# A change to a kernel

A Trainium2 kernel in Tile. Each change is traced through the code before it is run; then its result is given, and at the end why.

## The inputs

From the reference program:

~~~python
kernel_name = 'mk_decoder_preln_d4_seqx_r8_fec6e7'
~~~

The reference program's inputs, by name, type and shape:

~~~text
x: float32 [8, 256, 128]
ctx_1024: float32 [8, 512, 128]
mask_SxS2_bf1: bool [256, 512]
mask_BxS2_ik0: int32 [8, 512]
L0_attn_w_qkv: float32 [128, 3072]
L0_attn_w_out: float32 [1024, 128]
L0_attn_b_out: float32 [128]
L0_xattn_Wq: float32 [128, 128]
L0_xattn_bq: float32 [128]
L0_xattn_Wk: float32 [128, 128]
L0_xattn_bk: float32 [128]
L0_xattn_Wv: float32 [128, 128]
L0_xattn_bv: float32 [128]
L0_xattn_Wo: float32 [128, 128]
L0_xattn_bo: float32 [128]
L0_ffn_gate_w: float32 [8, 128]
L0_ffn_w13_weight: float32 [8, 512, 128]
L0_ffn_w2_weight: float32 [8, 128, 256]
L1_attn_Wq: float32 [128, 128]
L1_attn_bq: float32 [128]
L1_attn_Wk: float32 [128, 128]
L1_attn_bk: float32 [128]
L1_attn_Wv: float32 [128, 128]
L1_attn_bv: float32 [128]
L1_xattn_Wq: float32 [128, 128]
L1_xattn_bq: float32 [128]
L1_xattn_Wk: float32 [128, 128]
L1_xattn_bk: float32 [128]
L1_xattn_Wv: float32 [128, 128]
L1_xattn_bv: float32 [128]
L1_ffn_W_r: float32 [128, 128]
L1_ffn_W_k: float32 [128, 128]
L1_ffn_W_v: float32 [128, 128]
L1_ffn_mu_r: float32 [128]
L1_ffn_mu_k: float32 [128]
L2_attn_W_qkv: float32 [128, 384]
L2_attn_b_qkv: float32 [384]
L2_attn_W_proj: float32 [128, 128]
L2_attn_b_proj: float32 [128]
L2_xattn_Wq: float32 [128, 128]
L2_xattn_bq: float32 [128]
L2_xattn_Wk: float32 [128, 128]
L2_xattn_bk: float32 [128]
L2_xattn_Wv: float32 [128, 128]
L2_xattn_bv: float32 [128]
L2_xattn_Wo: float32 [128, 128]
L2_xattn_bo: float32 [128]
L2_ffn_clip_x: float32 [1]
L2_ffn_clip_down: float32 [1]
L2_ffn_w_gate: float32 [352, 128]
L2_ffn_w_up: float32 [352, 128]
L2_ffn_w_down: float32 [128, 352]
L3_attn_W_q: float32 [128, 128]
L3_attn_b_q: float32 [128]
L3_attn_W_k: float32 [128, 128]
L3_attn_b_k: float32 [128]
L3_attn_W_v: float32 [128, 128]
L3_attn_b_v: float32 [128]
L3_attn_W_o: float32 [128, 128]
L3_attn_b_o: float32 [128]
L3_xattn_Wq: float32 [128, 128]
L3_xattn_Wk: float32 [128, 128]
L3_xattn_Wv: float32 [128, 128]
L3_xattn_Wo: float32 [128, 128]
L3_xattn_Wg: float32 [128, 128]
L3_xattn_bg: float32 [128]
L3_ffn_qweights: int32 [6, 128, 128]
L3_ffn_scales: float32 [6, 128, 8]
L3_ffn_biases: float32 [6, 128]
L3_ffn_lora_a: float32 [6, 32, 128]
L3_ffn_lora_b: float32 [6, 128, 32]
L3_ffn_ln_gamma: float32 [3, 128]
L3_ffn_ln_beta: float32 [3, 128]
~~~

## The kernel

This version passes the check below. Parts that the changes do not touch are left out, as marked.

~~~python
import math
from contextlib import ExitStack
from types import SimpleNamespace
import numpy as np
import concourse.bass as bass
import concourse.tile as tile
from concourse import bass_isa, mybir
from concourse._compat import with_exitstack
from concourse.masks import make_identity
F32 = mybir.dt.float32
BF16 = mybir.dt.bfloat16
F32R = mybir.dt.float32r
I32 = mybir.dt.int32
U8 = mybir.dt.uint8
AF = mybir.ActivationFunctionType
ALU = mybir.AluOpType
AX = mybir.AxisListType
PSUM = bass.MemoryType.PSUM
P = 128
B, S, SK, D = 8, 256, 512, 128
H, DH = 16, 8
NT = B * S // P
NEG = -1.0e30
VW = DH + 1
TOP = 96
FLOOR = -1.0e20
ROUND = 12582912.0
EPS = 1e-5
ALL = (
    "L0_attn", "L0_xattn", "L0_ffn", "L1_attn", "L1_xattn", "L1_ffn",
    "L2_attn", "L2_xattn", "L2_ffn", "L3_attn", "L3_xattn", "L3_ffn",
)
OFFS = (0, 1, 2, 4, 8, 16, 32, 64, 128)
def _heads(w):
    return w.reshape(-1, 8, 2, DH).transpose(0, 2, 3, 1).reshape(-1, P)
def _col(v):
    return v.reshape(-1, 1)
def _chunks(w, n):
    out = np.zeros((n * P, w.shape[1]), np.float32)
    out[: w.shape[0]] = w
    return out.reshape(n, P, -1).transpose(1, 0, 2).reshape(P, -1)
def _rope_tables():
    ar = np.arange(0, DH, 2, dtype=np.float32)
    theta = (np.float32(1.0) / (np.power(np.float32(10000.0), ar) / np.float32(DH))).astype(np.float32)
    at = (np.arange(B, dtype=np.float32)[:, None] * theta[None, :]).astype(np.float32)
    cos, sin = np.cos(at), np.sin(at)
    one = np.concatenate([cos, cos, -sin, sin], -1).astype(np.float32)
    return np.broadcast_to(one.reshape(1, -1), (P, B * 16))
def _before(n):
    return np.broadcast_to(np.tril(np.ones((n, n), np.float32), -1).reshape(1, -1), (P, n * n))
def _fenwick():
    seen = np.arange(P)[:, None] >= np.array(OFFS)[None, :]
    return np.where(seen, 0.0, NEG).astype(np.float32)
def _weights(a):
    def mha(wq, wk, wv, wo, bq, bk):
        return {
            "wq": _heads(wq), "wk": _heads(wk), "wv": wv, "wo": wo,
            "bq": _heads(bq.reshape(1, -1)).T, "bk": _heads(bk.reshape(1, -1)).T,
        }
# ... lines 60 to 92 left out
    }
    w["L2_attn"] = {"wqkv": g("L2_attn_W_qkv"), "wo": g("L2_attn_W_proj"), "fenwick": _fenwick()}
    p = "L2_ffn_"
    w["L2_ffn"] = {
# ... lines 97 to 100 left out
    p = "L3_ffn_"
    fill = lambda m: np.concatenate([m.reshape(32, -1), np.zeros((96, m.size // 32), np.float32)], 0)
    w["L3_ffn"] = {
        "scales": g(p + "scales").transpose(1, 0, 2).reshape(P, -1),
        "bias": g(p + "biases").T,
        "la": fill(g(p + "lora_a").transpose(1, 0, 2)),
        "lb": fill(g(p + "lora_b").transpose(2, 0, 1)),
        "gamma": g(p + "ln_gamma").T, "beta": g(p + "ln_beta").T,
    }
# ... lines 110 to 114 left out
    w["L1_xattn"]["bv"] = wide(g("L1_xattn_bv"))
    w["L2_attn"]["b"], w["L2_attn"]["bo"] = wide(g("L2_attn_b_qkv")), wide(g("L2_attn_b_proj"))
    for p in ("L0_xattn", "L2_xattn"):
        w[p]["bv"], w[p]["bo"] = _col(g(p + "_bv")), wide(g(p + "_bo"))
# ... lines 119 to 139 left out
def _norm(E, b, engine=None):
    nc = E.nc
    st = E.ln.tile([P, 2, 6], F32, name="ln_st")
    mv = E.ln.tile([P, 2, 2], F32, name="ln_mv")
# ... lines 144 to 146 left out
    rstd = E.ln.tile([P, 2], F32, name="ln_rstd")
    nc.gpsimd.tensor_scalar(rstd, mv[:, :, 1], EPS, None, ALU.add)
    nc.gpsimd.tensor_tensor(rstd, rstd, E.neg_half[:, :2], ALU.pow)
    z = E.ln.tile([P, 2, D], F32, name="ln_z")
# ... lines 151 to 155 left out
def _normed(E, b, z, psum, turn_over=None):
    ps = psum.tile([P, 2, D], F32, tag="g", name="ln_ps")
    for q in range(2):
        if turn_over:
            turn_over(ps[:, q, :], z[:, q, :])
        else:
            E.nc.tensor.transpose(ps[:, q, :], z[:, q, :], E.ident)
    E.nc.scalar.copy(E.xt(b), ps.rearrange("p q t -> p (q t)"))
def _layer_norm(E, b, psum):
    _normed(E, b, _norm(E, b), psum)
def _pipeline(n, first, second, lag=1):
    for i in range(n + lag):
        if i < n:
            first(i)
        if i >= lag:
            second(i - lag)
def _l0_attn(E, ctx):
    nc, W = E.nc, E.w("L0_attn")
    wk = ctx.enter_context(E.tc.tile_pool(name="la", bufs=2))
    one = ctx.enter_context(E.tc.tile_pool(name="la1", bufs=1))
    pw = ctx.enter_context(E.tc.tile_pool(name="la_pw", bufs=2, space=PSUM))
    pg = ctx.enter_context(E.tc.tile_pool(name="la_pg", bufs=3, space=PSUM))
    scale = 64 ** -0.5
    cts = []
    for i in range(2):
        ct = one.tile([P, 8, P], F32, name=f"la_ct{i}")
        nc.gpsimd.memset(ct, 0.0)
        cts.append(ct)
    st = {}
    fills = E.heads.fills()
    def softmaxes(b):
        next(fills, lambda: None)()
        E.pre_add(b, W("bo"))
        qs = wk.tile([P, 2, 16, 64], F32, name="la_q")
        for q in range(2):
            ps = pw.tile([P, 16, 64], F32, tag="w", name="la_qps")
# ... lines 192 to 194 left out
                    flat[:, n * 512 : n * 512 + 512], E.xt(b)[:, q * P : q * P + P],
                    W("wq")[:, n * 512 : n * 512 + 512], start=True, stop=True,
                )
            mx = wk.tile([P, 16], F32, name="la_mx")
            nc.vector.tensor_reduce(mx, ps, AX.X, ALU.max)
            e = qs[:, q, :, :]
            nc.vector.tensor_tensor(e, ps, mx.unsqueeze(2).to_broadcast([P, 16, 64]), ALU.subtract)
            nc.scalar.activation(e, e, AF.Exp, scale=scale)
            sm = wk.tile([P, 16], F32, name="la_sm")
            nc.vector.tensor_reduce(sm, e, AX.X, ALU.add)
            nc.vector.reciprocal(sm, sm)
            nc.gpsimd.tensor_tensor(e, e, sm.unsqueeze(2).to_broadcast([P, 16, 64]), ALU.mult)
        ek = wk.tile([P, 8, S], F32, name="la_ek")
        sums = wk.tile([P, 8], F32, name="la_sums")
        nmx = wk.tile([P, 8], F32, name="la_nmx")
        for c2 in range(4):
            ps = pg.tile([P, 2, S], F32, tag="g", name="la_kps")
            for j in range(2):
                c = 2 * c2 + j
                nc.tensor.matmul(ps[:, j, :], W("wk")[:, c * P : c * P + P], E.xt(b), start=True, stop=True)
            nc.vector.tensor_reduce(nmx[:, 2 * c2 : 2 * c2 + 2], ps, AX.X, ALU.max, negate=True)
            for j in range(2):
                c = 2 * c2 + j
                nc.scalar.activation(
                    ek[:, c, :], ps[:, j, :], AF.Exp, bias=nmx[:, c : c + 1], accum_out=sums[:, c : c + 1]
                )
        nc.vector.reciprocal(sums, sums)
        st[b] = qs, ek, sums
    def combine(b):
        qs, ek, sums = st.pop(b)
        ks = one.tile([P, 2, 8, P], F32, name="la_k")
        for q in range(2):
            for h in range(2):
                ps = pg.tile([P, 4, P], F32, tag="g", name="la_tps")
                for c in range(4):
                    nc.tensor.transpose(ps[:, c, :], ek[:, 4 * h + c, q * P : q * P + P], E.ident)
                if h:
                    nc.scalar.copy(ks[:, q, 4 * h : 4 * h + 4, :], ps)
                else:
                    nc.vector.tensor_copy(ks[:, q, 4 * h : 4 * h + 4, :], ps)
        ct = cts[b % 2]
        qf = qs.rearrange("p q (c h) d -> p q c (h d)", h=2)
        ps = pw.tile([P, 8, P], F32, tag="w", name="la_cps")
        for c in range(8):
            for q in range(2):
                nc.tensor.matmul(ps[:, c, :], ks[:, q, c, :], qf[:, q, c, :], start=q == 0, stop=q == 1)
        for r in (slice(0, 64), slice(64, 128)):
            nc.vector.tensor_tensor(
                ct[r, :, r], ps[r, :, r], sums[r, :].unsqueeze(2).to_broadcast([64, 8, 64]), ALU.mult
            )
        ps = pw.tile([P, 8, P], F32, tag="w", name="la_gps")
        for c in range(8):
            nc.tensor.matmul(ps[:, c, :], ct[:, c, :], W("wo")[:, c * P : c * P + P], start=True, stop=True)
        gs = one.tile([P, 8, P], F32, name="la_g")
        nc.scalar.copy(gs, ps)
        ps = pg.tile([P, P], F32, tag="g", name="la_mps")
        for c in range(8):
            nc.tensor.matmul(ps, W("wvt")[:, c * P : c * P + P], gs[:, c, :], start=c == 0, stop=c == 7)
        m = wk.tile([P, P], F32, name="la_m")
        nc.vector.tensor_copy(m, ps)
        ps = pg.tile([P, 2, P], F32, tag="g", name="la_yps")
        for q in range(2):
            nc.tensor.matmul(ps[:, q, :], E.xt(b)[:, q * P : q * P + P], m, start=True, stop=True)
        E.add(b, ps)
        _layer_norm(E, b, pg)
        if b == 5:
            E.draining()
    _pipeline(B, softmaxes, combine)
class _Heads:
    def __init__(self, E, ctx):
        self.E, nc = E, E.nc
        one = ctx.enter_context(E.tc.tile_pool(name="hd", bufs=1, side="right"))
        self.g = ctx.enter_context(E.tc.tile_pool(name="hd_g", bufs=1, space=PSUM, side="right"))
        self.one = one
        self.q, self.k, self.v = [], [], []
        for i in range(2):
            self.v.append(one.tile([P, SK // P, H * VW + 32 - VW], F32, name=f"mh_v{i}"))
            self.k.append(one.tile([P, H // 2, SK], F32R, name=f"mh_k{i}"))
            self.q.append(one.tile([P, H, S], F32R, name=f"mh_q{i}"))
        self.made = 0
    def fills(self):
        fill = self.E.nc.gpsimd.memset
        for q, k, v in zip(self.q, self.k, self.v):
            yield lambda: fill(k[64:, :, :].bitcast(F32), 0.0)
            yield lambda: fill(k[TOP : TOP + 2, :, :].bitcast(F32), 1.0)
            yield lambda: (fill(q.bitcast(F32), 0.0), fill(v, 1.0))
    def third(self, ctx):
        pool = ctx.enter_context(self.E.tc.tile_pool(name="hd3", bufs=1))
        q = pool.tile([P, H, S], F32R, name="mh_q2")
        self.E.nc.gpsimd.memset(q.bitcast(F32), 0.0)
        self.q.insert(0, q)
    def begin(self, layer, keys, bias=True):
        E, nc, W = self.E, self.E.nc, self.E.w(layer)
        self.layer, self.keys, self.bias = layer, keys, bias
        self.n = keys(0).shape[1]
        self.ready = {}
        if bias:
            ps = self.g.tile([P, D], F32, tag="g", name="mh_bps")
            bvt = self.one.tile([P, D], F32, tag="bvt", name="mh_bvt")
            nc.gpsimd.tensor_copy(bvt, W("bv").to_broadcast([P, D]))
            nc.tensor.matmul(ps, bvt, W("wo"), start=True, stop=True)
            self.row = self.one.tile([P, D], F32, tag="row", name="mh_row")
            nc.vector.tensor_tensor(self.row, ps, W("bo"), ALU.add)
    def steps(self, b):
        E, nc, W, n = self.E, self.E.nc, self.E.w(self.layer), self.n
        i, at = self.made % 2, n * (self.made // 2 % (SK // n))
        q, k = self.q.pop(0), self.k[i][:, :, at : at + n]
        self.q.append(q)
        v = self.v[i][:, at // P : (at + n) // P, :]
        self.made += 1
        got = {}
        def project(what, src, m):
            ps = self.g.tile([P, m], F32, tag="g", name=f"mh_{what}ps")
            self.mm(ps, W("w" + what), src, start=True, stop=True)
            full = self.one.tile([P, m], F32, tag=f"{what}f", name=f"mh_{what}f")
            nc.scalar.activation(full, ps, AF.Identity, bias=W("b" + what))
            parts = self.one.tile([P, 2, m], F32R, tag=f"{what}p", name=f"mh_{what}p")
            nc.gpsimd.tensor_copy(parts[:, 0, :], full)
            nc.gpsimd.tensor_tensor(parts[:, 1, :], full, parts[:, 0, :], ALU.subtract)
            got[what] = parts.bitcast(F32)
        def spread_k(j):
            to = k[:64, :, :].bitcast(F32).rearrange("(a j) s n -> j a s n", j=4)
            nc.sync.dma_start(to[j], got["k"][:, (0, 1, 0, 1)[j], :])
        def spread_q(r, j):
            to = q[32 * r : 32 * r + 32, r::2, :].bitcast(F32).rearrange("(d j) s n -> j d s n", j=4)
            nc.sync.dma_start(to[j], got["q"][64 * r : 64 * r + 64, (0, 0, 1, 1)[j], :])
        def values():
            ps = self.g.tile([P, n // P, D], F32, tag="g", name="mh_vps")
            for c in range(n // P):
                self.mm(ps[:, c, :], self.keys(b)[:, c * P : c * P + P], W("wv"), start=True, stop=True)
            to = v[:, :, : H * VW].rearrange("p k (h d) -> p k h d", d=VW)
            nc.scalar.copy(to[:, :, :, :DH], ps.rearrange("p k (h d) -> p k h d", d=DH))
        def rest():
            if self.bias:
                E.pre_add(b, self.row)
            self.ready[b] = SimpleNamespace(q=q, k=k, v=v)
        two = lambda f, g: lambda: (f(), g())
        spread = [lambda j=j: spread_k(j) for j in range(4)]
        spread += [lambda r=r, j=j: spread_q(r, j) for j in range(4) for r in range(2)]
        early = [lambda: project("k", self.keys(b), n), lambda: project("q", E.xt(b), S), rest]
        return early, [two(*spread[i : i + 2]) for i in range(0, 12, 2)], values
    def mm(self, *a, **kw):
        return self.E.tc.keep_in_program_order(self.E.nc.tensor.matmul(*a, **kw))
    def turn_over(self, out, in_):
        return self.E.tc.keep_in_program_order(self.E.nc.tensor.transpose(out, in_, self.E.ident))
    def first(self):
        early, spread, values = self.steps(0)
        for f in early + spread + [values]:
            f()
def _heads_attention(E, ctx, causal=False, mask=None, key_bias=None, gate=False):
    hd, nc, W = E.heads, E.nc, E.w(E.heads.layer)
    n, ready = hd.n, hd.ready
    nk = n // P
    scale = DH ** -0.5
    masked = mask is not None or key_bias is not None
    lag = 12 if causal else 8
    slow = 2 if causal else 1
    wk = ctx.enter_context(E.tc.tile_pool(name="mh", bufs=2))
    sm = ctx.enter_context(E.tc.tile_pool(name="mhs", bufs=4))
    pe = ctx.enter_context(E.tc.tile_pool(name="mhe", bufs=4 if causal else 6))
    pg = hd.g
    ps_a = ctx.enter_context(E.tc.tile_pool(name="mh_pa", bufs=3, space=PSUM))
    ps_b = ctx.enter_context(E.tc.tile_pool(name="mh_pb", bufs=2, space=PSUM))
    mm = hd.mm
    turn_over = hd.turn_over
    todo = {}
    now = [0]
    def later(steps, f):
        todo.setdefault(now[0] + steps, []).append(f)
    units, extras = {}, {}
    def maxima(t):
        b, h = divmod(t, H)
        if h == 0 and key_bias:
            extras[b] = key_bias(b)
        if h % 4 == 0:
            u = units[t // 4] = SimpleNamespace(r=ready[b], es={}, extra=extras.get(b))
            u.nm = sm.tile([P, 3 if causal else 2, 4], F32, name="mh_nm")
        u = units[t // 4]
        q, k = u.r.q[:TOP, h, :], u.r.k[:TOP, h // 2, :]
        if causal:
            ps = ps_a.tile([P, 3, P], F32, tag="a", name="mh_sps")
            if u.extra:
                mm(ps, E.ident16, u.extra[0], start=True, stop=False, skip_group_check=True)
            else:
                mm(
                    ps[:, 0::2, :], E.ident16, E.later.unsqueeze(1).to_broadcast([P, 2, P]),
# ... lines 381 to 388 left out
        for c in range(2):
            ps = ps_a.tile([P, n], F32, tag="a", name="mh_sps")
# ... lines 391 to 394 left out
    def turn(i):
# ... lines 396 to 402 left out
        hi = sm.tile([P, 2, 4], F32R, name="mh_hi")
        nc.gpsimd.tensor_copy(hi, nm)
        u.nx = sm.tile([P, 2, 2, 4], F32, name="mh_nx")
        nc.gpsimd.tensor_copy(u.nx[:, :, 0, :], hi)
        nc.gpsimd.tensor_tensor(u.nx[:, :, 1, :], nm, hi, ALU.subtract)
    def turned(i):
        u = units[i]
        ps = pg.tile([P, 2, P], F32, tag="g", name="mh_mps")
        for c in range(2):
            turn_over(ps[:8, c, :], u.nx[:, c, :, :].rearrange("p a h -> p (a h)"))
        m = sm.tile([8, S], F32R, name="mh_m")
        nc.scalar.copy(m, ps[:8].rearrange("p c q -> p (c q)"))
        h0 = 4 * (i % 4)
        nc.scalar.dma_start(u.r.q[TOP : TOP + 2, h0 : h0 + 4, :].bitcast(F32), m.bitcast(F32))
    def exps(t):
        u, h = units[t // 4], t % H
        if causal:
            if h % 2:
                return
            ps = ps_b.tile([P, 2, 512], F32, tag="b", name="mh_bsps")
            for j in range(2):
                if u.extra:
                    mm(ps[:, j, :384], E.ident16, u.extra[1], start=True, stop=False, skip_group_check=True)
                else:
                    mm(
                        ps[:, j, :].rearrange("p (i q) -> p i q", q=P)[:, 0:3:2, :], E.later,
# ... lines 429 to 437 left out
            e = pe.tile([P, 2, 384], F32, tag="e", name="mh_e")
# ... lines 439 to 442 left out
        ps = ps_b.tile([P, nk, S], F32, tag="b", name="mh_bsps")
# ... lines 444 to 454 left out
        e = pe.tile([P, nk, S], F32, tag="e", name="mh_e")
# ... lines 456 to 459 left out
    if gate:
        gp = ctx.enter_context(E.tc.tile_pool(name="mhg", bufs=2))
    def gate_of(b):
        ps = pg.tile([P, 2, D], F32, tag="g", name="mh_gps")
        for c in range(2):
            mm(ps[:, c, :], E.xt(b)[:, c * P : c * P + P], W("wg"), start=True, stop=True)
        gates[b] = gp.tile([P, 2, D], F32, name="mh_gates")
        nc.vector.tensor_tensor(gates[b], ps, W("bg").unsqueeze(1).to_broadcast([P, 2, D]), ALU.add)
        nc.scalar.activation(gates[b], gates[b], AF.Sigmoid)
    def combine(i):
        u = units.pop(i)
        b, u4 = divmod(i, 4)
        ops = ps_a.tile([P, S], F32, tag="a", name="mh_ops")
# ... lines 473 to 480 left out
        if u4 % 2 == 0:
            osbs[b] = wk.tile([P, 2, S], F32, name="mh_osb")
# ... lines 483 to 485 left out
    def divide(b, s2):
        if s2 == 0:
            outs[b] = wk.tile([P, 2, 4, 4, DH], F32, name="mh_o")
        osb = osbs.pop(b)
        ps = pg.tile([P, 2, 2, 4, 32], F32, tag="g", name="mh_otps")
# ... lines 491 to 493 left out
        rs = wk.tile([P, 2, 2, 4], F32, name="mh_rs")
        if key_bias is not None:
            nc.vector.tensor_scalar(rs, ps[:, :, :, :, DH], 1e-30, None, ALU.max)
            nc.vector.reciprocal(rs, rs)
        else:
            nc.vector.reciprocal(rs, ps[:, :, :, :, DH])
        for q in range(2):
# ... lines 501 to 509 left out
    def finish(b):
        o = outs.pop(b).rearrange("p q s r d -> p q (s r d)")
        ps = pg.tile([P, 2, P], F32, tag="g", name="mh_ctps")
        for q in range(2):
            turn_over(ps[:, q, :], o[:, q, :])
        ot = wk.tile([P, 2, P], F32, name="mh_ot")
        nc.scalar.copy(ot, ps)
        later(slow, lambda: project_out(b, ot))
    def project_out(b, ot):
        ps = pg.tile([P, 2, D], F32, tag="g", name="mh_yps")
        for q in range(2):
            mm(ps[:, q, :], ot[:, q, :], W("wo"), start=True, stop=True)
        E.add(b, ps)
        z = _norm(E, b, nc.gpsimd)
        later(3 * slow, lambda: normed(b, z))
    def normed(b, z):
        _normed(E, b, z, pg, turn_over)
    free = lag + 4
    t, end = 0, H * B + lag + 4
    while t < end or todo:
        now[0] = t
        b, h = divmod(t, H)
        if b + 1 < B:
            if h == 0:
                early, spread, values = hd.steps(b + 1)
            if 2 <= h < 5:
                early[h - 2]()
            if 0 <= h - (5 if causal else 8) < 6:
                spread[h - (5 if causal else 8)]()
            if h == 13:
                values()
        if gate and b < B and h == 6:
            gate_of(b)
        if t < H * B:
            maxima(t)
            if t % 4 == 3:
                turn(t // 4)
        if t % 4 == 1 and 4 < t < H * B + 2:
            turned(t // 4 - 1)
        if 0 <= t - lag < H * B:
            exps(t - lag)
        c = t - lag - 4
        if c % 4 == 0 and 0 <= c < H * B:
            combine(c // 4)
        for f in todo.pop(t, ()):
# ... lines 555 to 558 left out
def _l0_xattn(E, ctx):
    nc = E.nc
    pool = ctx.enter_context(E.tc.tile_pool(name="msk", bufs=1))
    m = pool.tile([P, 2, SK], BF16, name="mask_b")
    mt = pool.tile([P, 4, S], BF16, name="mask_t")
    with E.tc.tile_pool(name="msk_raw", bufs=1) as rp, E.tc.tile_pool(name="msk_ps", bufs=2, space=PSUM) as pp:
        raw = rp.tile([P, 2, SK], U8, name="mask_raw")
        nc.sync.dma_start(raw, E.ins["mask"].rearrange("(q p) k -> p q k", p=P))
        f = rp.tile([P, 2, SK], F32, name="mask_f")
        nc.vector.tensor_scalar(f, raw, 0.0, NEG, ALU.is_equal, ALU.mult)
        nc.vector.tensor_copy(m, f)
        for q in range(2):
            ps = pp.tile([P, 4, P], F32, tag="m", name="mask_ps")
# ... lines 572 to 574 left out
    _heads_attention(E, ctx, mask=(m, mt))
def _l2_xattn(E, ctx):
    _heads_attention(E, ctx)
def _l3_attn(E, ctx):
    _heads_attention(E, ctx, causal=True)
def _l3_masks(E, ctx):
    nc = E.nc
    pool = ctx.enter_context(E.tc.tile_pool(name="km", bufs=1))
    mk = ctx.enter_context(E.tc.tile_pool(name="kmb", bufs=2))
    kb = pool.tile([P, B, 2, P], BF16, name="km")
    kt = pool.tile([P, B, 2], F32, name="km_t")
    with E.tc.tile_pool(name="km_raw", bufs=1) as rp:
        raw = rp.tile([P, B * S], I32, name="km_raw")
        nc.sync.dma_start(raw, E.ins["key_mask"].to_broadcast([P, B * S]))
        nc.gpsimd.tensor_scalar(kb.rearrange("p b i k -> p (b i k)"), raw, 0.0, NEG, ALU.is_equal, ALU.mult)
        rt = rp.tile([P, B * 2], I32, name="km_rt")
        nc.sync.dma_start(rt, E.ins["key_mask_t"])
        nc.gpsimd.tensor_scalar(kt.rearrange("p b i -> p (b i)"), rt, 0.0, NEG, ALU.is_equal, ALU.mult)
    cq = pool.tile([P, 3, P], F32, name="km_cq")
    ck = pool.tile([P, 3, P], F32, name="km_ck")
    for c, pattern, cm in ((cq, -1, 1), (ck, 1, -1)):
        nc.gpsimd.memset(c, 0.0)
        for i in (0, 2):
            nc.gpsimd.affine_select(
                out=c[:, i, :], in_=c[:, i, :], compare_op=ALU.is_ge, fill=NEG, base=0,
                pattern=[[pattern, P]], channel_multiplier=cm,
            )
    def key_bias(b):
        mq = mk.tile([P, 3, P], BF16, name="km_q")
        nc.gpsimd.tensor_tensor(mq[:, 0:2, :], cq[:, 0:2, :], kb[:, b, 0:1, :].to_broadcast([P, 2, P]), ALU.add)
        nc.gpsimd.tensor_tensor(mq[:, 2, :], cq[:, 2, :], kb[:, b, 1, :], ALU.add)
        mt = mk.tile([P, 3, P], BF16, name="km_k")
        nc.gpsimd.tensor_scalar(mt[:, 0:2, :], ck[:, 0:2, :], kt[:, b, 0:1], None, ALU.add)
        nc.gpsimd.tensor_scalar(mt[:, 2, :], ck[:, 2, :], kt[:, b, 1:2], None, ALU.add)
        return mq, mt
    return key_bias
def _l3_xattn(E, ctx):
    _heads_attention(E, ctx, causal=True, key_bias=E.key_bias, gate=True)
def _top2(E, pool, v, n, before):
# ... lines 614 to 616 left out
    eq = pool.tile(shape, F32, name=f"eq{n}")
# ... lines 618 to 620 left out
    gt = pool.tile(shape, F32, name=f"gt{n}")
    nc.vector.tensor_tensor(gt, other, own, ALU.is_gt)
    nc.vector.tensor_tensor(gt, gt, eq, ALU.add)
    rank = pool.tile([P, NT, n], F32, name=f"rank{n}")
# ... lines 625 to 627 left out
def _l0_ffn(E, ctx, pg):
    nc, W = E.nc, E.w("L0_ffn")
    wk = ctx.enter_context(E.tc.tile_pool(name="moe", bufs=2, side="right"))
    NE = 8
    comb = ctx.enter_context(E.tc.tile_pool(name="moe_c", bufs=1, side="right")).tile([P, NT, NE], F32, name="moe_comb")
    wide = lambda v: v.unsqueeze(2).to_broadcast([P, NT, NE])
    with E.tc.tile_pool(name="moe1", bufs=1, side="right") as one:
        ps = pg.tile([P, NT, NE], F32, tag="g", name="moe_rps")
# ... lines 636 to 639 left out
        sc = one.tile([P, NT, NE], F32, name="moe_sc")
        red = one.tile([P, NT], F32, name="moe_red")
# ... lines 642 to 647 left out
        groups = one.tile([P, NT, 4], F32, name="moe_groups")
# ... lines 649 to 657 left out
    def up(g, e):
        xt = E.xt2(g)
        act = wk.tile([P, 2, 512], F32, name="moe_act")
        for c in range(2):
            pgate = pg.tile([P, 512], F32, tag="g", name="moe_gps")
            pup = pg.tile([P, 512], F32, tag="g", name="moe_ups")
# ... lines 664 to 666 left out
            si = wk.tile([P, 512], F32, name="moe_si")
# ... lines 668 to 670 left out
    def down(g, e, act):
        ps = pg.tile([P, 4, D], F32, tag="g", name="moe_dps")
# ... lines 673 to 686 left out
    def unit(g):
        acts = {}
        def first(e):
            acts[e] = up(g, e)
        _pipeline(NE, first, lambda e: down(g, e, acts.pop(e)))
    return unit
def _l1_attn(E, ctx, pg):
    nc, W = E.nc, E.w("L1_attn")
    one = ctx.enter_context(E.tc.tile_pool(name="ra1", bufs=1, side="right"))
    wk = ctx.enter_context(E.tc.tile_pool(name="ra", bufs=2, side="right"))
    pp = ctx.enter_context(E.tc.tile_pool(name="rap", bufs=3, side="right"))
    scale = DH ** -0.5
    qkv = one.tile([P, 2, B, 3 * D], F32, name="ra_qkv")
    qk, v = qkv[:, :, :, : 2 * D], qkv[:, :, :, 2 * D :]
    halves = ((0, nc.vector), (1, nc.gpsimd))
    def row(i):
# ... lines 703 to 705 left out
        for q in range(2):
            ps = pg.tile([P, 3 * D], F32, tag="g", name="ra_ps")
# ... lines 708 to 710 left out
        t = wk.tile([P, 2, 32, DH], F32, name="ra_t")
# ... lines 712 to 715 left out
        full = wk.tile([P, 2, H, B], F32, name="ra_sc")
        sc = full[:, :, :, :n]
        for q, engine in halves:
            pr = pp.tile([P, B, D], F32, tag="p", name="ra_pr")
# ... lines 720 to 726 left out
        red = wk.tile([P, 2, H], F32, name="ra_red")
# ... lines 728 to 735 left out
        o = wk.tile([P, 2, D], F32, name="ra_o")
        for q, engine in halves:
            pr = pp.tile([P, H, DH, B], F32, tag="p", name="ra_pv")
# ... lines 739 to 747 left out
    def unit(g):
        row(2 * g)
        row(2 * g + 1)
    return unit
def _l1_xattn(E, ctx, pg):
    nc, W = E.nc, E.w("L1_xattn")
    wk = ctx.enter_context(E.tc.tile_pool(name="xa", bufs=2, side="right"))
    pe = ctx.enter_context(E.tc.tile_pool(name="xae", bufs=4, side="right"))
    scale = D ** -0.5
    st = {}
    def weigh(b):
        ps = pg.tile([P, S], F32, tag="g", name="xa_qps")
        nc.tensor.matmul(ps, W("wq"), E.xt(b), start=True, stop=True)
        qt = wk.tile([P, S], F32, name="xa_q")
        nc.scalar.activation(qt, ps, AF.Identity, bias=W("bq"))
        ps = pg.tile([P, SK], F32, tag="g", name="xa_kps")
        nc.tensor.matmul(ps, W("wk"), E.keys(b), start=True, stop=True)
        kt = wk.tile([P, SK], F32, name="xa_k")
        nc.scalar.activation(kt, ps, AF.Identity, bias=W("bk"))
        es = []
        for q in range(2):
            ps = pg.tile([P, SK], F32, tag="g", name="xa_sps")
            nc.tensor.matmul(ps, qt[:, q * P : q * P + P], kt, start=True, stop=True)
            nm = pe.tile([P, 1], F32, name="xa_nm")
            nc.vector.tensor_reduce(nm, ps, AX.X, ALU.max, negate=True)
            nc.vector.tensor_scalar(nm, nm, scale, None, ALU.mult)
            e = pe.tile([P, SK], F32, name="xa_e")
            sm = pe.tile([P, 1], F32, name="xa_sm")
# ... lines 776 to 778 left out
        ps = pg.tile([P, 4, D], F32, tag="g", name="xa_vps")
        for k in range(4):
            nc.tensor.matmul(ps[:, k, :], E.keys(b)[:, k * P : k * P + P], W("wv"), start=True, stop=True)
        v = wk.tile([P, 4, D], F32, name="xa_v")
        nc.vector.tensor_tensor(v, ps, W("bv").unsqueeze(1).to_broadcast([P, 4, D]), ALU.add)
        st[b] = es, v
    def apply(b):
        es, v = st.pop(b)
        for q, (e, sm) in enumerate(es):
            ps = pg.tile([P, 4, P], F32, tag="g", name="xa_tps")
            for k in range(4):
                nc.tensor.transpose(ps[:, k, :], e[:, k * P : k * P + P], E.ident)
            et = wk.tile([P, 4, P], F32, name="xa_et")
            nc.scalar.copy(et, ps)
            ps = pg.tile([P, D], F32, tag="g", name="xa_ops")
# ... lines 794 to 799 left out
def _l1_ffn(E, ctx, pg):
    nc, W = E.nc, E.w("L1_ffn")
    one = ctx.enter_context(E.tc.tile_pool(name="rk1", bufs=1, side="right"))
    wk = ctx.enter_context(E.tc.tile_pool(name="rk", bufs=2, side="right"))
    rest = one.tile([P, 2], F32, name="rk_rest")
# ... lines 805 to 807 left out
    def mix(g):
        for i, n in enumerate(("mu_r", "mu_k")):
            t = wk.tile([P, 2, S], F32, name="rk_t")
            nc.vector.tensor_scalar(t, E.xt2(g, 1), rest[:, i : i + 1], None, ALU.mult)
            m = wk.tile([P, 2, S], F32, name=f"rk_m{i}")
            nc.vector.scalar_tensor_tensor(m, E.xt2(g), W(n), t, ALU.mult, ALU.add)
            mixed[g, i] = m.rearrange("p b t -> p (b t)")
    def channels(g):
        mr, mk = mixed.pop((g, 0)), mixed.pop((g, 1))
        ps = pg.tile([P, 512], F32, tag="g", name="rk_kps")
        nc.tensor.matmul(ps, W("wk"), mk, start=True, stop=True)
        k = wk.tile([P, 512], F32, name="rk_k")
        nc.scalar.activation(k, ps, AF.Relu)
        nc.scalar.activation(k, k, AF.Square)
        ps = pg.tile([P, 4, D], F32, tag="g", name="rk_rps")
        for t in range(4):
            nc.tensor.matmul(ps[:, t, :], mr[:, t * P : t * P + P], W("wr"), start=True, stop=True)
        r = wk.tile([P, 4, D], F32, name="rk_r")
        nc.scalar.activation(r, ps, AF.Sigmoid)
        ps = pg.tile([P, 4, D], F32, tag="g", name="rk_ops")
        for t in range(4):
            nc.tensor.matmul(ps[:, t, :], k[:, t * P : t * P + P], W("wv"), start=True, stop=True)
        nc.vector.tensor_tensor(r, ps, r, ALU.mult)
        for b in range(2):
            E.add(2 * g + b, r[:, 2 * b : 2 * b + 2, :])
            _layer_norm(E, 2 * g + b, pg)
    def unit(g):
        mix(g)
        channels(g)
    return unit
def _l2_attn(E, ctx, pg):
    nc, W = E.nc, E.w("L2_attn")
    wk = ctx.enter_context(E.tc.tile_pool(name="fa", bufs=2))
    scale = DH ** -0.5
    NO = len(OFFS)
    heads = lambda a: a.rearrange("p (h d) -> p h d", d=DH)
    st = {}
    def weigh(t):
        b, half = divmod(t, 2)
        at = slice(half * P, half * P + P)
        if half == 0:
            E.pre_add(b, W("bo"))
        offs = [o for o in OFFS if o < P * (half + 1)]
        no = len(offs)
        ps = pg.tile([P, D], F32, tag="g", name="fa_qps")
        nc.tensor.matmul(ps, E.xt(b)[:, at], W("wqkv")[:, :D], start=True, stop=True)
        q = wk.tile([P, D], F32, name="fa_q")
        nc.vector.tensor_tensor(q, ps, W("b")[:, :D], ALU.add)
        qb = wk.tile([P, D], F32, tag="fa_s", name="fa_qb")
        nc.gpsimd.tensor_tensor(qb, q, W("b")[:, D : 2 * D], ALU.mult)
        pr = wk.tile([P, NO, D], F32, name="fa_pr")
        v = wk.tile([P, NO, D], F32, name="fa_v")
        for i in range(0, no, 2):
            n = min(2, no - i)
            ps = pg.tile([P, 2, 2 * D], F32, tag="g", name="fa_kvps")
            for j in range(n):
                nc.tensor.matmul(ps[:, j, :], E.xt(b, offs[i + j])[:, at], W("wqkv")[:, D:], start=True, stop=True)
            nc.vector.tensor_tensor(
                pr[:, i : i + n, :], ps[:, :n, :D], q.unsqueeze(1).to_broadcast([P, n, D]), ALU.mult
            )
            nc.scalar.copy(v[:, i : i + n, :], ps[:, :n, D:])
        sb = wk.tile([P, H], F32, name="fa_sb")
        nc.vector.tensor_reduce(sb, heads(qb), AX.X, ALU.add)
        sc = wk.tile([P, NO, H], F32, name="fa_sc")
        a = sc[:, :no, :]
        nc.vector.tensor_reduce(a, pr[:, :no, :].rearrange("p o (h d) -> p o h d", d=DH), AX.X, ALU.add)
        nc.vector.tensor_tensor(a, a, sb.unsqueeze(1).to_broadcast([P, no, H]), ALU.add)
        if half == 0:
            nc.vector.tensor_tensor(a, a, W("fenwick")[:, :no].unsqueeze(2).to_broadcast([P, no, H]), ALU.add)
        red = wk.tile([P, H], F32, name="fa_red")
        wide = red.unsqueeze(1).to_broadcast([P, no, H])
        nc.vector.tensor_reduce(red, a.rearrange("p o h -> p h o"), AX.X, ALU.max)
        nc.vector.tensor_tensor(a, a, wide, ALU.subtract)
        nc.scalar.activation(a, a, AF.Exp, scale=scale)
        nc.vector.tensor_reduce(red, a.rearrange("p o h -> p h o"), AX.X, ALU.add)
        nc.vector.reciprocal(red, red)
        nc.vector.tensor_tensor(a, a, wide, ALU.mult)
        v4 = v[:, :no, :].rearrange("p o (h d) -> p o h d", d=DH)
        nc.gpsimd.tensor_tensor(v4, v4, a.unsqueeze(3).to_broadcast([P, no, H, DH]), ALU.mult)
        st[t] = v[:, :no, :]
    def apply(t):
        o = wk.tile([P, D], F32, tag="fa_s", name="fa_o")
        nc.vector.tensor_reduce(o, st.pop(t).rearrange("p o c -> p c o"), AX.X, ALU.add)
        nc.vector.tensor_tensor(o, o, W("b")[:, 2 * D :], ALU.add)
        ps = pg.tile([P, P], F32, tag="g", name="fa_tps")
        nc.tensor.transpose(ps, o, E.ident)
        ot = wk.tile([P, P], F32, name="fa_ot")
        nc.scalar.copy(ot, ps)
        ps = pg.tile([P, D], F32, tag="g", name="fa_yps")
        nc.tensor.matmul(ps, ot, W("wo"), start=True, stop=True)
        nc.vector.tensor_tensor(E.x[:, t, :], ps, E.x[:, t, :], ALU.add)
        if t % 2:
            _layer_norm(E, t // 2, pg)
    return lambda g: _pipeline(4, lambda i: weigh(4 * g + i), lambda i: apply(4 * g + i))
def _middle(E, names):
    with ExitStack() as last, ExitStack() as scope:
        pg = last.enter_context(E.tc.tile_pool(name="mid_pg", bufs=7, space=PSUM))
        units = [MIDDLE[n](E, last if n == "L2_attn" else scope, pg) for n in names]
        for s in range(len(names) + 3):
            if s == len(names) + 2:
                scope.close()
                E.draining()
            for k in reversed(range(len(names))):
                if 0 <= s - k < 4:
                    units[k](s - k)
def _l2_ffn(E, ctx):
    nc, W = E.nc, E.w("L2_ffn")
    one = ctx.enter_context(E.tc.tile_pool(name="qf1", bufs=1))
    wk = ctx.enter_context(E.tc.tile_pool(name="qf", bufs=2))
    pg = ctx.enter_context(E.tc.tile_pool(name="qf_pg", bufs=7, space=PSUM))
    IC = ((0, P), (1, P), (2, 96))
    def quantise(to, of, inv, engine=nc.vector):
        t = wk.tile([P, 512], F32, name="qf_t")
        n, w = to.shape[0], to.shape[1]
        u = t[:n, :w]
        engine.tensor_scalar(u, of, inv, 127.0, ALU.mult, ALU.min)
        engine.tensor_scalar(u, u, -128.0, ROUND, ALU.max, ALU.add)
        engine.tensor_scalar(to, u, -ROUND, None, ALU.add)
    def inverse(name, s, n=P):
        inv = one.tile([P, s.shape[1]], F32, name=name)
        nc.vector.reciprocal(inv[:n, :], s[:n, :])
        return inv
    def transposed(to, of):
        n, w = of.shape
        ps = pg.tile([P, P], F32, tag="g", name="qf_tps")
        nc.tensor.transpose(ps[:w, :n], of, E.ident[:n, :n])
        nc.vector.tensor_copy(to, ps[:w, :n])
    wq, ws = {}, {}
    for name in ("gate", "up"):
        s = one.tile([P, 3], F32, name=f"qf_s_{name}")
        wt = one.tile([P, 3, P], BF16, name=f"qf_w_{name}")
        for c, n in IC:
            src = W(name)[:n, c * P : c * P + P]
            nc.vector.tensor_reduce(s[:n, c : c + 1], src, AX.X, ALU.max, apply_absolute_value=True)
            nc.vector.tensor_scalar(s[:n, c : c + 1], s[:n, c : c + 1], 1.0 / 127.0, None, ALU.mult)
            inv = wk.tile([P, 1], F32, name="qf_winv")
            nc.vector.reciprocal(inv[:n, :], s[:n, c : c + 1])
            i = wk.tile([P, P], F32, name="qf_int")
            quantise(i[:n, :], src, inv[:n, :])
            transposed(wt[:, c, :n], i[:n, :])
        wq[name], ws[name] = wt, s
    sd = one.tile([P, 1], F32, name="qf_s_down")
    nc.vector.tensor_reduce(sd, W("down"), AX.X, ALU.max, apply_absolute_value=True)
    nc.vector.tensor_scalar(sd, sd, 1.0 / 127.0, None, ALU.mult)
    wi = one.tile([P, 352], F32, name="qf_down_int")
    quantise(wi, W("down"), inverse("qf_inv_down", sd))
    wd = one.tile([P, 3, P], BF16, name="qf_w_down")
    for c, n in IC:
        transposed(wd[:n, c, :], wi[:, c * P : c * P + n])
    diag = one.tile([P, P], F32, name="qf_diag")
    nc.vector.tensor_scalar(diag, E.ident, sd, None, ALU.mult)
    ps = pg.tile([P, P], F32, tag="g", name="qf_srow")
    nc.tensor.matmul(ps, E.ones, diag, start=True, stop=True)
    srow = one.tile([P, D], F32, name="qf_row")
    nc.vector.tensor_copy(srow, ps)
    def scale_of(clip, parts, name):
        m = one.tile([P, 1], F32, name=name + "_m")
        nc.vector.tensor_reduce(m, parts, AX.X, ALU.max)
        s = one.tile([P, 1], F32, name=name + "_s")
        nc.gpsimd.partition_all_reduce(s, m, P, bass_isa.ReduceOp.max)
        nc.vector.tensor_scalar(s, s, clip, 1.0 / 127.0, ALU.mult, ALU.mult)
        return s
    clips = one.tile([P, 2], F32, name="qf_clips")
    for i, n in enumerate(("clip_x", "clip_down")):
        nc.scalar.activation(clips[:, i : i + 1], W(n), AF.Sigmoid)
    parts = one.tile([P, B], F32, name="qf_xm")
    for b in range(B):
        nc.vector.tensor_reduce(parts[:, b : b + 1], E.xt(b), AX.X, ALU.max, apply_absolute_value=True)
    sx = scale_of(clips[:, 0:1], parts, "qf_x")
    inv = inverse("qf_x_inv", sx)
    sg = one.tile([P, 3], F32, name="qf_sg")
    su = one.tile([P, 3], F32, name="qf_su")
    for c, n in IC:
        for to, s in ((sg, ws["gate"]), (su, ws["up"])):
            nc.vector.tensor_scalar(to[:n, c : c + 1], s[:n, c : c + 1], sx[:n, :], None, ALU.mult)
    h = one.tile([P, 3, 4, 512], F32, name="qf_h")
    hm = one.tile([P, 12], F32, name="qf_hm")
    nc.gpsimd.memset(hm, 0.0)
    for g in range(4):
        xq = wk.tile([P, 512], BF16, name="qf_xq")
        for b in range(2):
            quantise(xq[:, b * S : b * S + S], E.xt(2 * g + b), inv)
        for c, n in IC:
            pgate = pg.tile([P, 512], F32, tag="g", name="qf_gps")
            nc.tensor.matmul(pgate[:n, :], wq["gate"][:, c, :n], xq, start=True, stop=True)
            pup = pg.tile([P, 512], F32, tag="g", name="qf_ups")
            nc.tensor.matmul(pup[:n, :], wq["up"][:, c, :n], xq, start=True, stop=True)
            si = wk.tile([P, 512], F32, name="qf_si")
# ... lines 996 to 1002 left out
    for g in range(4):
        hq = wk.tile([P, 3, 512], BF16, name="qf_hq")
        for c, n in IC:
            quantise(hq[:n, c, :], h[:n, c, g, :], inv_h[:n, :])
        ps = pg.tile([P, 4, D], F32, tag="g", name="qf_dps")
# ... lines 1008 to 1012 left out
        y = wk.tile([P, 4, D], F32, name="qf_y")
# ... lines 1014 to 1019 left out
def _l3_ffn(E, ctx):
    nc, W = E.nc, E.w("L3_ffn")
    one = ctx.enter_context(E.tc.tile_pool(name="lf1", bufs=1))
    wk = ctx.enter_context(E.tc.tile_pool(name="lf", bufs=4))
    hp = ctx.enter_context(E.tc.tile_pool(name="lfh", bufs=8))
    pg = ctx.enter_context(E.tc.tile_pool(name="lf_pg", bufs=7, space=PSUM))
    weff = one.tile([P, 6, D], F32, name="lf_w")
    for i in range(6):
        w = wk.tile([P, D], F32, name="lf_dq")
# ... lines 1029 to 1032 left out
        ps = pg.tile([P, D], F32, tag="g", name="lf_wps")
        nc.tensor.matmul(ps, w, E.ident, start=True, stop=False)
# ... lines 1035 to 1041 left out
    def narrow(blk, g):
        ps = pg.tile([P, 4, D], F32, tag="g", name="lf_yps")
# ... lines 1044 to 1046 left out
        z = wk.tile([P, 4, D], F32, name="lf_z")
        row = W("brow")[:, blk * D : blk * D + D]
        nc.vector.tensor_tensor(z, ps, row.unsqueeze(1).to_broadcast([P, 4, D]), ALU.add)
        st = wk.tile([P, 4, 6], F32, name="lf_st")
        mv = wk.tile([P, 4, 2], F32, name="lf_mv")
# ... lines 1052 to 1054 left out
        rstd = wk.tile([P, 4], F32, name="lf_rstd")
# ... lines 1056 to 1062 left out
    def widen(blk, g):
        ps = pg.tile([P, 512], F32, tag="g", name="lf_zps")
        for t in range(4):
            nc.tensor.transpose(ps[:, t * P : t * P + P], zs[g][:, t, :], E.ident)
        a = wk.tile([P, 512], F32, name="lf_a")
# ... lines 1068 to 1070 left out
        ps = pg.tile([P, 512], F32, tag="g", name="lf_ops")
        nc.tensor.matmul(ps, weff[:, 2 * blk + 1, :], a, start=True, stop=True)
        new = hp.tile([P, 2, S], F32, name="lf_h")
# ... lines 1074 to 1076 left out
    def leave(g):
        ps = pg.tile([P, 4, D], F32, tag="g", name="lf_tps")
        for t in range(4):
            nc.tensor.transpose(ps[:, t, :], flat(h[g])[:, t * P : t * P + P], E.ident)
        for b in range(2):
            E.add(2 * g + b, ps[:, 2 * b : 2 * b + 2, :])
            E.store(2 * g + b)
    zs = {}
    def second(i):
        blk, g = divmod(i, 4)
        widen(blk, g)
        if blk == 2:
            leave(g)
    _pipeline(12, lambda i: narrow(*divmod(i, 4)), second, lag=2)
HEADS = {
    "L0_xattn": lambda E: E.heads.begin("L0_xattn", E.keys),
    "L2_xattn": lambda E: E.heads.begin("L2_xattn", E.keys),
    "L3_attn": lambda E: E.heads.begin("L3_attn", E.xt),
    "L3_xattn": lambda E: E.heads.begin("L3_xattn", lambda b: E.keys(b)[:, :S], bias=False),
}
LAYERS = {
    "L0_attn": _l0_attn, "L0_xattn": _l0_xattn, "L2_xattn": _l2_xattn, "L2_ffn": _l2_ffn,
    "L3_attn": _l3_attn, "L3_xattn": _l3_xattn, "L3_ffn": _l3_ffn,
}
MIDDLE = {
    "L0_ffn": _l0_ffn, "L1_attn": _l1_attn, "L1_xattn": _l1_xattn, "L1_ffn": _l1_ffn, "L2_attn": _l2_attn,
}
@with_exitstack
def kernel_body(ctx: ExitStack, tc: tile.TileContext, ins, at, out, layers=ALL):
    nc = tc.nc
    const = ctx.enter_context(tc.tile_pool(name="const", bufs=1))
    E = SimpleNamespace(nc=nc, tc=tc, ins=ins)
    E.ln = ctx.enter_context(tc.tile_pool(name="ln", bufs=3))
    E.x = const.tile([P, NT, D], F32, name="x")
    xin = ins["x"].rearrange("(t p) d -> p t d", p=P)
    for b in range(B):
        (nc.sync, nc.scalar)[b % 2].dma_start(E.x[:, 2 * b : 2 * b + 2, :], xin[:, 2 * b : 2 * b + 2, :])
    big = ctx.enter_context(tc.tile_pool(name="big", bufs=1))
    small = ctx.enter_context(tc.tile_pool(name="small", bufs=2))
    blocks = {}
    def load(layer, pool=None):
        src = ins["w_" + layer]
        n = src.shape[1]
        if pool:
            t = pool.tile([P, n], F32, name="w_" + layer)
        else:
            t = (big if n > 2048 else small).tile([P, n], F32, tag="w", name="w_" + layer)
        nc.sync.dma_start(t[:, : n // 2], src[:, : n // 2])
        nc.sync.dma_start(t[:, n // 2 :], src[:, n // 2 :])
        blocks[layer] = t
    def w(layer):
        return lambda name: blocks[layer][:, at[layer, name][0] : sum(at[layer, name])]
    E.w = w
    load(layers[0])
    ctx_t = const.tile([P, B * SK], F32, name="ctx_t")
    for b in range(0, B, 2):
        nc.scalar.dma_start(ctx_t[:, b * SK : (b + 2) * SK], ins["ctx_t"][:, b * SK : (b + 2) * SK])
    E.keys = lambda b: ctx_t[:, b * SK : (b + 1) * SK]
    E.ident = const.tile([P, P], F32, name="ident")
    make_identity(nc, E.ident)
    E.ident16 = const.tile([P, P], BF16, name="ident16")
    nc.vector.tensor_copy(E.ident16, E.ident)
    E.ones = const.tile([P, P], F32, name="ones")
    nc.gpsimd.memset(E.ones, 1.0)
    E.neg_half = const.tile([P, 4], F32, name="neg_half")
    nc.gpsimd.memset(E.neg_half, -0.5)
    tri = const.tile([P, P], F32, name="tri")
    nc.gpsimd.memset(tri, 0.0)
    nc.gpsimd.affine_select(
        out=tri, in_=tri, compare_op=ALU.is_ge, fill=NEG, base=0, pattern=[[-1, P]], channel_multiplier=1
    )
    E.later = const.tile([P, P], BF16, name="later")
    nc.gpsimd.tensor_copy(E.later, tri)
    xts = []
    for g in range(4):
        t = const.tile([P, 2, P + S], F32, name=f"xt{g}")
        nc.gpsimd.memset(t[:, :, :P], 0.0)
        xts.append(t)
    E.xt = lambda b, back=0: xts[b // 2][:, b % 2, P - back : P - back + S]
    E.xt2 = lambda g, back=0: xts[g][:, :, P - back : P - back + S]
    def add(b, y):
        v = E.x[:, 2 * b : 2 * b + 2, :]
        nc.vector.tensor_tensor(v, y, v, ALU.add)
    def pre_add(b, row):
        v = E.x[:, 2 * b : 2 * b + 2, :]
        nc.gpsimd.tensor_tensor(v, v, row.unsqueeze(1).to_broadcast([P, 2, D]), ALU.add)
    oview = out.rearrange("(t p) d -> p t d", p=P)
    def store(b):
        nc.sync.dma_start(oview[:, 2 * b : 2 * b + 2, :], E.x[:, 2 * b : 2 * b + 2, :])
    E.add, E.pre_add, E.store = add, pre_add, store
    with tc.tile_pool(name="first_ps", bufs=4, space=PSUM) as first:
        for b in range(B):
            _layer_norm(E, b, first)
    hd = ctx.enter_context(ExitStack())
    begun = set()
    def heads(fill=True):
        E.heads = _Heads(E, hd)
        if fill:
            for f in E.heads.fills():
                f()
    def begin(layer):
        if layer in HEADS and layer not in begun:
            begun.add(layer)
            if not E.heads:
                heads()
            HEADS[layer](E)
            E.heads.first()
    E.heads = None
    if layers[0] == "L0_attn":
        heads(fill=False)
    late = ctx.enter_context(ExitStack())
    parts, i = [], 0
    while i < len(layers):
        n = 1
        while layers[i] in MIDDLE and i + n < len(layers) and layers[i + n] in MIDDLE:
            n += 1
        parts.append(layers[i : i + n])
        i += n
    for i, part in enumerate(parts):
        layer, following = part[0], parts[i + 1][0] if i + 1 < len(parts) else None
        E.draining = lambda: begin(following)
        if layer in MIDDLE:
            hd.close()
            E.heads = None
            with tc.tile_pool(name="mid_w", bufs=1) as pool:
                for n in part[1:]:
                    load(n, pool)
                if following:
                    load(following)
                _middle(E, part)
            continue
        if following:
            load(following)
        begin(layer)
        if layer == "L3_attn" or (layer == "L3_xattn" and i == 0):
            E.heads.third(late)
            E.key_bias = _l3_masks(E, late)
        with ExitStack() as scope:
            LAYERS[layer](E, scope)
        if layer == "L3_xattn":
            late.close()
    if layers[-1] != "L3_ffn":
        for b in range(B):
            store(b)
def kernel(**inputs):
    import concourse.bacc as bacc
    from concourse.bass_utils import run_bass_kernel_spmd
    arrays, at = _pack(inputs)
    nc = bacc.Bacc("TRN2", target_bir_lowering=False, num_devices=1)
    ins = {
        name: nc.dram_tensor("in_" + name, a.shape, mybir.dt.from_np(a.dtype), kind="ExternalInput").ap()
        for name, a in arrays.items()
    }
    out = nc.dram_tensor("out_x", (B * S, D), F32, kind="ExternalOutput").ap()
    with tile.TileContext(nc) as tc:
        kernel_body(tc, ins, at, out)
    r = run_bass_kernel_spmd(nc, [{"in_" + n: a for n, a in arrays.items()}], core_ids=[0])
    return np.asarray(r.results[0]["out_x"]).reshape(B, S, D)
~~~

## The check

Each version is built for the chip and then run in the instruction-level simulator with its race detector on. The run must end, and the outputs must be finite and agree with the reference within bounds. A version can fail by a data race, a semaphore race, a deadlock, NaN or inf, wrong values, a read of memory that it has not written, or a refusal by the build. The simulator fills memory that was never written with NaN and refuses most reads of bytes that still belong to an earlier tile. Tile gives a tile its slot at its first write; tiles of one tag take their slots in the order in which the code first writes them, while other ready work may be reordered; a deadlock over slots is found when the kernel is built.

## Change 1, to the kernel above

~~~diff
--- before.py
+++ after.py
@@ -1171,16 +1171,19 @@
     begun = set()
     def heads(fill=True):
         E.heads = _Heads(E, hd)
-        if fill:
-            for f in E.heads.fills():
-                f()
+        E.unfilled = list(E.heads.fills()) if fill else []
     def begin(layer):
         if layer in HEADS and layer not in begun:
             begun.add(layer)
             if not E.heads:
                 heads()
+            fills, E.unfilled = E.unfilled, []
+            for f in fills[:3]:
+                f()
             HEADS[layer](E)
             E.heads.first()
+            for f in fills[3:]:
+                f()
     E.heads = None
     if layers[0] == "L0_attn":
         heads(fill=False)
~~~

### Trace

1. The diff, in order.
 - `heads`: the immediate loop `for f in E.heads.fills(): f()` becomes `E.unfilled = list(E.heads.fills()) if fill else []`. This touches the fills of the SBUF tiles `mh_k0/1`, `mh_q0/1`, `mh_v0/1` (pool "hd", right side).
 - `begin`, before `HEADS[layer](E)`: takes the list, empties `E.unfilled`, and calls `fills[:3]`.
 - `begin`, after `E.heads.first()`: calls `fills[3:]`.
 - No shape, pool tag, PSUM bank or explicit semaphore changes.

2. Is `E.unfilled` set before `begin` reads it? Every `_Heads` is made inside `heads`, which assigns it, and `begin` calls `heads()` if `E.heads` is None. With `layers[0] == "L0_attn"`, `heads(fill=False)` sets it to `[]`. The name always exists, and `E` is a SimpleNamespace, so assignment is allowed.

3. L0 path. `_l0_attn` makes its own generator, `fills = E.heads.fills()`, and calls `next(fills, lambda: None)()` in each `softmaxes(b)`. At b=0 the generator is suspended in its first trip, with q, k, v the index-0 tiles; b=3 is the first trip with index 1; b=6 and b=7 get the default. `E.draining()` comes at combine(5), which runs at i=6 after softmaxes(6), so all six fills precede `begin("L0_xattn")`. There both slices are empty. This path is unaltered.

4. When is the list non-empty? `ALL` splits into L0_attn, L0_xattn, the five-layer middle part, then L2_xattn and so on. For the middle part, `hd.close()` and `E.heads = None` run. At s = 5+2 = 7, `_middle` calls `scope.close()` and `E.draining()`, hence `begin("L2_xattn")`, then `heads()` with fill=True. New tiles `mh_v0 ... mh_q1` are made and the list holds six lambdas.

5. Which tiles do those lambdas fill? The intent is that `fills[:3]` are for index 0 and `fills[3:]` for index 1. The generator reads `for q, k, v in zip(self.q, self.k, self.v): yield lambda: fill(k[64:, :, :].bitcast(F32), 0.0)`. The lambdas have no default arguments, so they look up `k`, `q`, `v` in the generator's frame when called. Formerly each was called while the generator was paused in its own trip. Now `list(...)` runs the generator to its end first, and the shared variables keep the last trip's values: `self.q[1]`, `self.k[1]`, `self.v[1]`. Tracing the calls:
 - fills[0]: `mh_k1[64:]` = 0; fills[1]: `mh_k1[96:98]` = 1; fills[2]: `mh_q1` = 0, `mh_v1` = 1.
 - fills[3..5]: the same three tiles again.
 No call reaches `mh_k0`, `mh_q0` or `mh_v0`.

6. Who else writes the index-0 tiles? `first()` calls `steps(0)` with `made` = 0: i = 0, at = 0 (n = 512 for L2_xattn), and `self.q.pop(0)` gives `mh_q0`. The writes are:
 - `spread_k` to `k[:64, :, :]` only; partitions 64 to 127 of `mh_k0` get none.
 - `spread_q` to `q[32 * r : 32 * r + 32, r::2, :]`: partitions 0-31 for even heads and 32-63 for odd heads. The other halves, and 64-95, get none.
 - `values` to `to[:, :, :, :DH]`: columns 0-7 of each 9; the ninth column and the padding stay unwritten.
 - `turned` writes only `u.r.q[TOP : TOP + 2, ...]`, on 96 and 97.

7. Who reads the gaps? `maxima` takes `q, k = u.r.q[:TOP, h, :], u.r.k[:TOP, h // 2, :]`, TOP = 96. At t = 0, b = 0, h = 0, `u.r` is `ready[0]`, the index-0 tiles. The matmul line itself is left out, but these are the operands prepared for it. Partitions 64-95 of `mh_k0` and 32-95 of head 0 in `mh_q0` have no writer. The contraction covers them, and a zero on the other side is absent too. The bytes were earlier SBUF of the closed "hd" pool or the middle's right-side pools, so they hold another tile's data, or NaN where never written.

8. Does the new order of `fills[3:]` harm index 1? `steps(1)` runs later, in `_heads_attention`, so all its fills are traced before the spreads. The repeated memsets are write-after-write on the same tiles, on one queue and tracked by Tile. That place closes.

9. L3_attn and L3_xattn reuse the same `_Heads`; `E.unfilled` is `[]`, so nothing mends the index-0 tiles there. With `third`, a separate `mh_q2` gets its own memset, but `k[0]` and `v[0]` remain incomplete.

10. Weighing. The late-bound lambdas leave `mh_k0`, `mh_q0` and `mh_v0` without their fills from L2_xattn on, on every schedule. The first consumer met is the score product of row 0, reading partitions beyond the spread ones. The expected failure is a refused read of unwritten or stale bytes. NaN in the scores comes second, should those bytes be read as never-written memory, and finite wrong values third.

Verdict before the run: it reads memory that it has not written, or goes out of bounds (chance of passing: 2 in 100).

### Result

The version read memory that it had not written, or went out of bounds.

~~~text
RuntimeError: Attempt to read data for sbuf tensor mh_q0_8386 (id: 1106) accessed memory that's potentially conflicting with
  - xa_et_8024 (line 791, id: 1040)
~~~

## Trying a fix

Steps 5 to 7 found this. The message names mh_q0_8386, whose gaps still hold bytes of xa_et_8024 (line 791, a tile of L1_xattn). Binding k, q and v when each lambda is yielded makes list(...) harmless and keeps the split fills.

~~~diff
--- before.py
+++ after.py
@@ -276,7 +276,7 @@
         fill = self.E.nc.gpsimd.memset
         for q, k, v in zip(self.q, self.k, self.v):
-            yield lambda: fill(k[64:, :, :].bitcast(F32), 0.0)
-            yield lambda: fill(k[TOP : TOP + 2, :, :].bitcast(F32), 1.0)
-            yield lambda: (fill(q.bitcast(F32), 0.0), fill(v, 1.0))
+            yield lambda k=k: fill(k[64:, :, :].bitcast(F32), 0.0)
+            yield lambda k=k: fill(k[TOP : TOP + 2, :, :].bitcast(F32), 1.0)
+            yield lambda q=q, v=v: (fill(q.bitcast(F32), 0.0), fill(v, 1.0))
     def third(self, ctx):
         pool = ctx.enter_context(self.E.tc.tile_pool(name="hd3", bufs=1))
~~~

With bound defaults, `fills[:3]` fills index 0 before `first()` writes its spreads and values there, and `fills[3:]` fills index 1 before `steps(1)`. The calls in `_l0_attn` pass no arguments and stay the same. No tile or byte is added. The remaining risk is the later first write of the index-1 tiles, but each has its own tag and slot, so a slot deadlock is unlikely. Chance of passing: 95 in 100.

The patched version passed the check.

The pass confirms the cause and the placing of the index-1 fills after `first()`; the patched version was not run on a chip. The defaults cure the fault and give up nothing of the change: no order is added, and the split fills stay. Another place to mend is `heads`: call each lambda while the generator is paused in its own trip, with `for f in E.heads.fills(): f()` as before the change, which gives up the split fills.

## Why change 1 failed

A Python lambda without bound defaults looks up its names when it is called, here in the frame of the generator `fills`. The kernel before the change had the same lambdas, protected because each was called while the generator was paused in its own trip, in `for f in E.heads.fills(): f()` and in `next(fills, lambda: None)()`. A chip would likely be harmed too (not run): by the printed operands of `maxima`, whose matmul is left out, stale rows of q and k enter the contraction, and the ninth column of `mh_v0`, meant to be 1.0, is stale.

The trace in hindsight. The forecast was right. Step 5 decided it: "the shared variables keep the last trip's values". Step 6's recount of the gaps holds. Step 7 rested partly on a left-out line: the score matmul of `maxima` is not printed, though its operands are, and the message does not name the reading instruction, so that matmul is only likely. The result settles step 7's doubt over what the gaps hold, stale bytes or NaN: for the bytes of `mh_q0` that were read, an earlier tile's. Step 8's order for index 1 also holds: the patched version fills those tiles after `first()` and passes.

To carry over. When lambdas made in a Python loop, a generator's included, are called only after the loop has moved on, check whether each lambda binds its loop variables; if not, list which tiles every call really writes, and compare with the full range that later reads cover.
